# A change to a kernel

A Trainium2 kernel in raw Bass. Each change is traced through the code before it is run; then its result is given, and at the end why.

## The inputs

From the reference program:

~~~python
kernel_name = 'mk_adj_preln_d4_adj_r2_604ab9'
~~~

The reference program's inputs, by name, type and shape:

~~~text
x: float32 [4096, 128]
adj: float32 [4096, 4096]
L0_gnn_W: float32 [128, 128]
L0_gnn_b: float32 [128]
L0_gnn_gamma: float32 [128]
L0_gnn_beta: float32 [128]
L1_gnn_W: float32 [128, 128]
L1_gnn_b: float32 [128]
L2_gnn_W: float32 [128, 128]
L2_gnn_B: float32 [128]
L2_gnn_mu: float32 [1]
L2_gnn_sigma: float32 [1]
L3_gnn_weight: float32 [128, 128]
L3_gnn_bias: float32 [128]
~~~

## The kernel

This version passes the check below. Parts that the changes do not touch are left out, as marked.

~~~python
import concourse.bass as bass
from concourse import mybir
from contextlib import ExitStack
P = 128
N = 4096
PANEL = 512
NP = N // PANEL
B = PANEL // P
NBLK = N // P
TILE_SLOTS = 9
S_SLOTS = 3
KEEP_AT, USE_AT = (0, 2, 3, 5), (-8, -6, -5, -4)
ONES_AHEAD = 2
KEPT_LOAD_AHEAD = 9
Y_SLOTS = 2
MAIN_BANKS, CHAIN_BANKS, SMALL_BANKS = 3, 2, 3
ROW_SUMS_BANK = ("main", 1)
IN, L0, L1A, L1B, L2, L3 = "input", 0, 1, 2, 3, 4
# ... lines 19 to 24 left out
PARTED = (2, 3, 4, 5, 7)
HALVED_TILES = ((0, 0), (1, 1), (2, 2))
X_PAIR_BEHIND = {(0, 0): 1, (2, 4): 2, (4, 3): 3}
FIRST_ROW = ("norm 0 norm 1", "scale 0 transpose 0", "scale 1 support 0", "transpose 1 support 1", "", "", "bias 0 bias 1", "")
COLUMN_ORDERS = {2: "product 0 0 norm 2", 3: "product 2 0", 4: "scale 2 product 3 0", 5: "product 4 0 transpose 2",
                 7: ""}
# ... lines 31 to 37 stand in the diff
        "xxx..x..",
        ".x.x.xx.",
        "xx...xxx",
# ... lines 41 to 51 left out
STAGES = {
# ... lines 53 to 59 left out
MAKES = {("batch_norm", "scale"): (L1A, 2), (L1A, "dense"): (L1B, 2),
         (L1B, "support"): (L2, 2), (L2, "norm"): (L3, 1)}
def sweeps():
    up = range(NP)
    fresh_last = lambda i, rest: [*range(i - 1), *rest, *range(max(i - 1, 0), i)]
    rows = [(i, j, False, j <= i or early_layer0(i, j)) for i in up
            for j in ([0] if i == 1 else []) + fresh_last(i, range(NP - 1, i, -1))[:7 if i != 1 else 6] + [i]]
    parted = [t for t in rows if t[0] in PARTED and t[1] == 0]
    rows = [t for t in rows if t not in parted]
    rows[NP:NP] = parted
    l0 = [(i, j, True, False) for i in up for j in range(i + 1, NP) if not early_layer0(i, j)]
    l1a = [(i, j, True, False) for j in up for i in (0, 1)] + [(1, 0, False, True)]
    l1a += [(i, j, True, j < i) for i in range(2, NP) for j in fresh_last(i, range(i, NP))]
# ... lines 73 to 81 stand in the diff
                 first=False, last=False, operand=None, products=0, ready=None, stages=None,
                 norm=None, ev=None, ev_free=0, rows=None, rows_free=0, ht=None, ht_free=0, ht_e=None,
                 support=None, chain_count=0, main_count=0, n=None):
        self.kind, self.layer = kind, layer
        self.i, self.j, self.visit = i, j, visit
        self.k = k
        self.e, self.bank, self.bank_uses = e, bank, bank_uses
        self.bank_free = bank_free
        self.first, self.last = first, last
        self.operand, self.ready = operand, ready
        self.products, self.stages = products, stages
        self.norm = norm
        self.ev, self.ev_free = ev, ev_free
        self.rows, self.rows_free = rows, rows_free
        self.ht, self.ht_free, self.ht_e = ht, ht_free, ht_e
        self.support = support
        self.chain_count, self.main_count = chain_count, main_count
        self.n = n
        self.held = False
class Planner:
# ... lines 102 to 108 stand in the diff
        self.made_by, self.due, self.made = {}, {}, {}
        self.silu_norms = []
# ... lines 111 to 116 stand in the diff
    def small(self, kind, **fields):
        e = self.count["small"]
        self.count["small"] += 1
        return self.emit(kind, e=e, bank=e % SMALL_BANKS, bank_uses=e // SMALL_BANKS, **fields)
    def take(self, buffer):
        readers = self.readers[buffer]
        readers.append(None)
        n = len(readers) - 1
        return {buffer: n, buffer + "_free": readers[n - 2] + 1 if n >= 2 else 0}
    def stage(self, panel):
        _, what = panel.stages.pop(0)
        layer, i = panel.layer, panel.i
        if what == "dense":
# ... lines 130 to 136 stand in the diff
                self.count["biased"] += 1
                made_by = ("activated", s.biased)
            if layer == L1B:
# ... lines 140 to 151 left out
        elif what == "bn_apply":
            ev = self.take("ev")
            panel.ev, panel.ready = ev["ev"], ("bn_applied", i + 1)
            self.emit("bn_apply", i=i, **ev)
        elif what == "norm":
            s = self.emit("norm", layer=layer, i=i, norm=self.count["norm"], rows=None, e=None)
            self.count["norm"] += 1
            if layer == L1B:
                half = self.take("rows")
# ... lines 161 to 169 left out
            made_by = ("norm", s.norm)
# ... lines 171 to 190 left out
        if (layer, what) in MAKES:
# ... lines 192 to 194 left out
    def begin(self, layer, i, start, **fields):
        panel = Step("panel", layer=layer, i=i, stages=[(start + d, w) for d, w in STAGES[layer]], **fields)
        self.open.append(panel)
        return panel
# ... lines 199 to 201 left out
        def run(orders):
            words = orders.split()
            while words:
                what, i = words.pop(0), int(words.pop(0))
                if what == "product":
                    j = int(words.pop(0))
                    self.product(visit_of[i, j], L0, i, j, "spill" if i in PARTED and j == 0 else "chain")
                else:
                    assert inputs[i].stages[0][1] == what, (what, i)
                    self.stage(inputs[i])
        for i, j, _, _ in rows:
# ... lines 213 to 251 left out
        self.first_visits = len(self.visits)
    def run_due(self):
        for panel in self.open:
            while panel.stages and panel.stages[0][0] <= self.tick:
                self.stage(panel)
        self.open = [p for p in self.open if p.stages]
        ready = [t for t in self.late if self.due.get((t[1], t[3]), 1 << 30) <= self.tick]
        kept = [t for t in self.late if t[0] <= len(self.visits) - (HOLD)]
        if kept or ready:
            for t in ready + [t for t in kept if t not in ready]:
                self.late.remove(t)
                self.product(*t, "chain")
            self.run_due()
    def take_until(self, made, what):
        while what not in made:
            self.stage(next(panel for panel in self.open if panel.stages))
    def need(self, layer, j):
        self.take_until(self.made_by, (layer, j))
    def product(self, v, layer, i, j, kind):
        self.need(layer, j)
        key = (kind, layer, i)
        if key not in self.groups:
            taken = [g.bank for g in self.groups.values()]
            if kind == "spill":
                free = [("main", 0), ("main", MAIN_BANKS - 1)]
            else:
                free = [(kind, b) for b in range(MAIN_BANKS if kind == "main" else CHAIN_BANKS)]
# ... lines 279 to 284 stand in the diff
        g.products += 1
        last = g.products == self.size[key]
        if (layer, i, j) == (L3, NP - 1, NP - 1):
# ... lines 288 to 298 left out
        self.bank_user[g.bank] = (kind, n + 1)
        self.bank_used[g.bank] = k + 1
# ... lines 301 to 305 left out
        elif kind == "chain":
            self.emit("chain_evacuate", layer=layer, i=i, bank=g.bank, k=k, main_count=self.count["main"])
            self.made["partial", layer, i] = n + 1
            if (layer, i) == (L0, NP - 1):
                self.emit("degree_rows_load")
# ... lines 311 to 321 stand in the diff
        uses = [s for s in products if s.layer == L2]
        at = {}
        seeds, masks, freed, before = [], [], [], 0
# ... lines 325 to 327 left out
        def place(k, order, step):
            at.setdefault(k, []).append((order, step))
        for n, s in enumerate(keeps + uses):
            keep, slot = s.layer == L1A, n % S_SLOTS
            fields = dict(n=n, visit=s.visit, i=s.i, j=s.j)
            free = freed[n - S_SLOTS] if n >= S_SLOTS else (0, None)
            before = max(before, free[0])
            if keep or not kept_in_dram(s.i, s.j):
# ... lines 336 to 346 left out
                ready = ("masked", counts["masked"], counts["cleared"] if s.i == s.j else 0)
# ... lines 348 to 359 left out
            else:
# ... lines 361 to 363 left out
                step.free, step.stored = free[1], stored[s.i, s.j]
                place(before, n, step)
                ready = ("loaded", slot, slot_loads[slot])
# ... lines 367 to 378 stand in the diff
        self.steps = steps + due
# ... lines 380 to 387 stand in the diff
            v = self.visits[s.visit]
            if s.kind == "product":
                v.k = s.k + 1
# ... lines 391 to 394 left out
            elif s.kind == "row_part":
                v.parted = s.n + 1
            elif s.kind == "radial_mask":
                v.radial = s.ready[1]
# ... lines 399 to 409 stand in the diff
            visit.turn = turns[slot]
            if visit.before is not None:
                at = max(at, last[visit.before])
# ... lines 413 to 415 left out
        steps = [Step("load", visit=v) for v in loads.get(-1, [])]
# ... lines 417 to 419 left out
        self.steps = steps
    def run(self):
        all_sweeps = sweeps()
        for main, chain, tiles in all_sweeps:
            for i, j, m, ch in tiles:
                held = main == L0 and held_to_the_end(i)
                if chain == L0 and i in PARTED and j == 0:
                    self.size["spill", L0, i] = 1
                    continue
                for key, on in ((("main", main, i), m and not held), (("chain", chain, i), ch), (("chain", L0, i), held)):
                    self.size[key] = self.size.get(key, 0) + on
        for n, (main, chain, tiles) in enumerate(all_sweeps):
            if main == L1A:
                self.layer0_visits = len(self.visits)
            if chain == L0:
                self.first_sweep(tiles)
                continue
            if main == L1A:
                self.made["bias3"] = self.small("batch_norm").e
                for i in range(NP):
                    self.begin("batch_norm", i, self.tick + i)
                while (L1A, 0) not in self.made_by:
# ... lines 442 to 447 stand in the diff
                v = len(self.visits)
                self.visits.append(Step("visit", i=i, j=j))
                if m:
                    self.product(v, main, i, j, "chain" if main == L0 and held_to_the_end(i) else "main")
                if (main, i, j) == LAST_ROW_AFTER:
                    self.small("degree_rows")
                    self.product(self.last_row, L0, NP - 1, NP - 1, "chain")
                if ch:
                    if self.due.get((chain, j), 1 << 30) <= self.tick:
                        self.product(v, chain, i, j, "chain")
                    else:
                        self.late.append((v, chain, i, j))
                self.run_due()
# ... lines 461 to 466 stand in the diff
def graph_layers_kernel(nc, x_in, adj_in, w0, b0, gamma, beta, w1, b1, w2, b2, mu, sigma, w3, b3, out):
# ... lines 468 to 474 stand in the diff
        def sem(name):
            return ctx.enter_context(nc.semaphore(name))
        kept = nc.dram_tensor("kept_weights", [NP, NP, P, B, PANEL], fp32, kind="Internal").ap()
        degrees = nc.dram_tensor("degrees", [NBLK, P], fp32, kind="Internal").ap()
        tiles = sb("tiles", [P, TILE_SLOTS, B, PANEL])
# ... lines 480 to 482 left out
        operands = [sb("operand_a", [P, NBLK, P]), sb("operand_b", [P, NBLK, P])]
        partial = sb("partial", [P, NP, PANEL])
# ... lines 485 to 488 left out
        sums_t = sb("sums_t", [P, 2, PANEL])
        rows = sb("rows", [P, 2, B, P])
        rows_t = sb("rows_t", [P, 2, PANEL])
        silu = sb("silu", [P, 2, B, P])
# ... lines 493 to 499 left out
        radial = sb("radial", [P, 5])
        ident = sb("ident", [P, P])
        ones = sb("ones", [P, P])
# ... lines 503 to 523 left out
            return ctx.enter_context(nc.psum_tensor(name, [P, PANEL], fp32))
        flat = [b[:, n, :, :].rearrange("p b n -> p (b n)") for b in (silu, scratch) for n in range(2)]
        spilled = dict(zip(PARTED, [sums_t[:, 0, :], sums_t[:, 1, :]] + flat))
        banks = {("main", b): psum(f"main_{b}") for b in range(MAIN_BANKS)}
# ... lines 528 to 533 stand in the diff
        x_loaded = [sem(f"x_loaded_{n}") for n in range(NP // 2)]
        second_half_loaded = {v: sem(f"second_half_loaded_{v}") for v in HALVED_TILES}
        first_consts_loaded = sem("first_consts_loaded")
        consts_loaded = sem("consts_loaded")
        zeroed = sem("zeroed")
        consts_made = sem("consts_made")
        ones_added = sem("ones_added")
        support0_biased = sem("support0_biased")
        activated = sem("activated")
        products_done = sem("products_done")
        small_done = sem("small_done")
        small_taken = [sem(f"small_taken_{b}") for b in range(SMALL_BANKS)]
        main_taken = sem("main_taken")
        chain_taken = sem("chain_taken")
        rows_added = sem("rows_added")
        parts_made = sem("parts_made")
        spill_taken = sem("spill_taken")
# ... lines 551 to 560 left out
        normed = sem("normed")
# ... lines 562 to 577 left out
        exp_done = sem("exp_done")
        weights_masked = sem("weights_masked")
        diagonal_cleared = sem("diagonal_cleared")
# ... lines 581 to 586 stand in the diff
        dve_order = sem("dve_order")
        def on_all(v):
            return v.rearrange("(a n) -> a n", a=1).broadcast_to([P, P])
# ... lines 590 to 598 left out
        def wait_loaded(engine, v):
            engine.wait_ge(tile_loaded[visits[v].slot], 16 * visits[v].turn)
        def tile_of(v):
            slot = visits[v].slot
            return tiles[:, slot, :, :] if slot < TILE_SLOTS else weights[:, S_SLOTS - 1 - (slot - TILE_SLOTS), :, :]
# ... lines 604 to 627 left out
        def _(sp):
            def load_x(pair):
                pair_blocks = slice(2 * B * pair, 2 * B * pair + 2 * B)
                sp.dma_start(x[:, pair_blocks, :], x_in[:, pair_blocks, :]).then_inc(x_loaded[pair], 16)
            load_x(0)
            for s in steps:
                if s.kind == "load":
                    v = visits[s.visit]
                    if v.before is not None:
                        old = visits[v.before]
                        if old.k:
                            sp.wait_ge(products_done, old.k)
                        if old.added:
# ... lines 641 to 646 stand in the diff
                        halves = [(slice(0, 2), tile_loaded[v.slot]), (slice(2, 4), halved(s.visit))]
                    else:
                        halves = [(slice(0, 4), tile_loaded[v.slot])]
                    for part, loaded in halves:
                        sp.dma_start(tile_of(s.visit)[:, part, :], adj_in[v.i, v.j, :, part, :]).then_inc(loaded, 16)
                    if s.visit < FIRST_VISITS and (v.i, v.j) in X_PAIR_BEHIND:
                        load_x(X_PAIR_BEHIND[v.i, v.j])
                elif s.kind == "radial_load":
                    sp.wait_ge(weights_stored[s.stored[0]], 16 * s.stored[1])
                    wait_slot_free(sp, s.free)
                    sp.dma_start(weights[:, s.n % S_SLOTS, :, :], kept[s.i, s.j, :, :, :])\
                        .then_inc(weights_loaded[s.n % S_SLOTS], 16)
        @block.gpsimd
        def _(pool):
# ... lines 661 to 712 left out
        def _(act):
            order = [0]
            def then(ins):
                order[0] += 1
                ins.then_inc(act_order, 1)
                act.wait_ge(act_order, order[0])
# ... lines 719 to 724 left out
            for s in steps:
# ... lines 726 to 734 left out
                elif s.kind == "transpose":
                    if s.ht_free:
                        act.wait_ge(small_done, s.ht_free)
# ... lines 738 to 742 left out
                elif s.kind == "degrees":
                    act.wait_ge(folds_done, s.i + 1)
                    nc.scalar.activation(deg_in[:, blocks], row_sums[:, blocks], ACT.Copy, bias=DEG_EPS)
                    nc.scalar.activation(row_sum[:, blocks], row_sums[:, blocks], ACT.Copy).then_inc(sums_read, 1)
                    act.wait_ge(support0_biased, s.i + 1)
                    act.wait_ge(degree_ready, s.i + 1)
# ... lines 749 to 754 stand in the diff
                    wait_taken(act, s.e)
                    act.dma_start(degrees[:, :], degree_line).then_inc(degrees_stored, 16)
                elif s.kind == "spill":
                    act.wait_ge(products_done, s.k + 1)
                    nc.scalar.activation(spilled[s.i], banks[s.bank][:, :], ACT.Copy).then_inc(spill_taken, 1)
                elif s.kind == "degree_rows_load":
                    act.wait_ge(products_done, max(v.k for v in visits[:FIRST_VISITS] if v.slot > TILE_SLOTS))
# ... lines 762 to 765 left out
                elif s.kind == "scale":
# ... lines 767 to 775 left out
                    for b in range(HALF if first_half_first(s) else 0, B):
                        to = rows[:, s.rows % 2, b, :] if s.layer == IN else operand_of[L1A][:, B * s.i + b, :]
# ... lines 778 to 780 left out
                elif s.kind == "bn_apply":
# ... lines 782 to 784 left out
                    if s.i == 0:
                        nc.scalar.activation(sums_t[:, s.ev % 2, 0:HALF * P], partial[:, s.i, 0:HALF * P], ACT.Relu,
                                             scale=bn_affine[:, 0:1], bias=bn_affine[:, 2:3]).then_inc(first_applied, 1)
                        nc.scalar.activation(sums_t[:, s.ev % 2, HALF * P:PANEL], partial[:, s.i, HALF * P:PANEL], ACT.Relu,
                                             scale=bn_affine[:, 0:1], bias=bn_affine[:, 2:3]).then_inc(bn_applied, 1)
# ... lines 790 to 840 left out
        def _(dve):
            order = [0]
            def then(ins):
                order[0] += 1
                ins.then_inc(dve_order, 1)
                dve.wait_ge(dve_order, order[0])
# ... lines 847 to 895 left out
            for s in steps:
# ... lines 897 to 946 left out
                elif s.kind == "layer0_evacuate":
                    part = partial[:, s.i, :]
# ... lines 949 to 967 left out
                elif s.kind == "batch_norm":
                    dve.wait_ge(layer0_out, NP)
# ... lines 970 to 976 left out
                    nc.vector.tensor_scalar(bn_affine[:, 2:3], bn_affine[:, 1:2], bn_rstd[:, :], col_vec[:, 1:2],
                                            ALU.mult, ALU.add).then_inc(bn_affine_ready, 1)
                    dve.wait_ge(small_done, s.e + 1)
                    then(nc.vector.tensor_copy(radial[:, 0:2], small[s.bank][:, P:P + 2]))
                    then(nc.vector.reciprocal(radial[:, 2:3], radial[:, 0:1]))
# ... lines 982 to 987 stand in the diff
                        dve.wait_ge(small_done, s.ev_free)
                    to = sums_t[:, s.ev % 2, :]
                    if ends_by_halves(s.layer, s.i):
                        dve.wait_ge(chain_taken, s.chain_count)
                        nc.vector.tensor_tensor(to[:, 0:HALF * P], banks[s.bank][:, 0:HALF * P],
                                                partial[:, s.i, 0:HALF * P], ALU.add).then_inc(last_half_ready, 1)
                        nc.vector.tensor_tensor(to[:, HALF * P:PANEL], banks[s.bank][:, HALF * P:PANEL],
                                                partial[:, s.i, HALF * P:PANEL], ALU.add).then_inc(main_taken, 1)
                    elif s.chain_count:
                        dve.wait_ge(chain_taken, s.chain_count)
                        nc.vector.tensor_tensor(to, banks[s.bank][:, :], partial[:, s.i, :], ALU.add)\
                            .then_inc(main_taken, 1)
                    else:
                        nc.vector.tensor_copy(to, banks[s.bank][:, :]).then_inc(main_taken, 1)
# ... lines 1002 to 1037 left out
                elif s.kind == "dense" and ends_by_halves(s.layer, s.i):
                    dve.wait_ge(stored[s.result % 2], 16 * (s.result // 2))
                    for half, e in ((range(0, HALF), s.e_first), (range(HALF, B), s.e)):
                        dve.wait_ge(small_done, e + 1)
                        for b in half:
                            n = B * s.i + b
                            last = nc.vector.scalar_tensor_tensor(
# ... lines 1045 to 1047 left out
                elif s.kind == "dense" and s.layer == L3:
# ... lines 1049 to 1055 left out
                    for b in range(B):
                        n = B * s.i + b
                        last = nc.vector.scalar_tensor_tensor(
# ... lines 1059 to 1075 left out
                elif s.kind == "radial_mask":
                    dve.wait_ge(exp_done, s.m + 1)
                    nc.vector.scalar_tensor_tensor(
                        out=weights[:, s.n % S_SLOTS, :, :], in0=tile_of(s.visit), scalar=CUTOFF,
                        in1=recips[:, s.m % Y_SLOTS, :, :], op0=ALU.is_lt, op1=ALU.mult).then_inc(weights_masked, 1)
        @block.tensor
        def _(pe):
            def wait_operand(made_by):
                what, n = made_by
                if what == "small":
                    wait_taken(pe, n)
                elif what == "activated":
                    pe.wait_ge(activated, n + 1)
                elif what == "norm":
                    pe.wait_ge(normed, n + 1)
            def wait_sums(ready):
# ... lines 1092 to 1097 stand in the diff
            pe.wait_ge(first_consts_loaded, 32)
            for s in steps:
                if s.bank_uses:
                    pe.wait_ge(small_taken[s.bank], s.bank_uses)
                if s.kind == "product":
                    if s.layer == L2:
                        wait_weights(pe, s.ready)
                        moving = weights[:, s.n % S_SLOTS, :, :]
                    else:
                        wait_loaded(pe, s.visit)
                        if halved(s.visit):
                            pe.wait_ge(halved(s.visit), 16)
                        moving = tile_of(s.visit)
                    if s.layer == L3 and s.i == s.j:
                        pe.wait_ge(ones_added, B * s.ones)
                    by_half = s.layer == L1A and s.first and s.i == s.j == 0
                    if not by_half:
                        wait_operand(s.operand)
                    group, evacuations = s.bank_free
# ... lines 1117 to 1123 stand in the diff
                            pe.wait_ge(operand0_ready, B * s.operand[1] + b + 1)
                        if by_half and b < HALF:
                            pe.wait_ge(first_scaled, b + 1)
                        elif by_half and b == HALF:
# ... lines 1128 to 1133 stand in the diff
                    for b in range(HALF):
                        last = nc.tensor.matmul(small[s.bank][:, b * P:b * P + P],
                                                sums_t[:, s.ev % 2, b * P:b * P + P],
                                                w_sb[:, 3, :], start=True, stop=True)
                    last.then_inc(small_done, 1)
                elif s.kind == "dense":
# ... lines 1140 to 1146 stand in the diff
                    pe.wait_ge(first_applied, 1)
                    for b in range(HALF):
                        last = nc.tensor.transpose(small[s.bank][:, b * P:b * P + P],
                                                   sums_t[:, s.ev % 2, b * P:b * P + P], ident[:, :])
                    last.then_inc(small_done, 1)
                elif s.kind == "untranspose":
                    wait_sums(s.ready)
# ... lines 1154 to 1156 left out
                    last.then_inc(small_done, 1)
                elif s.kind == "transpose":
                    pe.wait_ge(normed, s.norm + 1)
# ... lines 1160 to 1189 left out
def kernel(**inputs):
# ... lines 1191 to 1196 left out
    for name in _INS:
# ... lines 1198 to 1203 left out
        args.append(nc.dram_tensor(f"in_{name}_dram", a.shape, _mybir.dt.from_np(a.dtype), kind="ExternalInput").ap())
    for i, (shape, dtype) in enumerate(_OUTS):
        dt = _mybir.dt.from_np(_np.dtype(dtype))
        args.append(nc.dram_tensor(f"out_{i}_dram", shape, dt, kind="ExternalOutput").ap())
# ... lines 1208 to 1211 left out
~~~

## The check

Each version is built for the chip and then run in the instruction-level simulator with its race detector on. The run must end, and the outputs must be finite and agree with the reference within bounds. A version can fail by a data race, a semaphore race, a deadlock, NaN or inf, wrong values, a read of memory that it has not written, or a refusal by the build. The simulator fills memory that was never written with NaN and refuses most reads of bytes that still belong to an earlier tile.

## Change 1, to the kernel above

~~~diff
--- before.py
+++ after.py
@@ -31,7 +31,10 @@
 SECOND_ROW = ("", "product 5 0 support 2", "", "product 7 0", "", "", "", "")
 INPUT_ORDERS = {1: ("norm",), 3: ("scale",), 5: ("transpose",), 6: ("support",)}
 LN_SLOTS = 8
-LAST_BUT_ONE = (NP - 1, NP - 2)
+IN_THE_LAST_SWEEP = ((NP - 1, NP - 2), (1, 0), (5, 4))
+SQUARES = ((0, 0), (0, 1), (0, 2), (0, 3), (1, 2), (1, 3), (2, 2), (2, 3))
+F_HALF = P // 2
+TOP, BOTTOM = slice(0, F_HALF), slice(F_HALF, P)
 KEPT = ("x..x..x.",
         "x...x...",
         "xxx.x...",
@@ -73,9 +76,8 @@
     turn = [(1, 1), (2, 2), (0, 0), (1, 0), (2, 1), (2, 0)]
     turn += [(i, j) for i in range(3, NP) for j in fresh_last(i, [i])]
     l1b = [(NP - 1 - i, NP - 1 - j, True, j < i) for i, j in turn]
-    l2 = [(i, j, True, j < i and (i, j) != LAST_BUT_ONE) for i, j in turn]
-    l3 = [(i, j, True, False) for i in up for j in range(i, NP)]
-    l3[-1:-1] = [(*LAST_BUT_ONE, True, False)]
+    l2 = [(i, j, True, j < i and (i, j) not in IN_THE_LAST_SWEEP) for i, j in turn]
+    l3 = [(i, j, True, False) for i, j in ((2, 2), (2, 3), (3, 3), (6, 6), (6, 7), (7, 6), (7, 7))]
     return [(None, L0, rows), (L0, None, l0), (L1A, L1B, l1a), (L1B, L2, l1b), (L2, L3, l2), (L3, None, l3)]
 class Step:
     def __init__(self, kind, layer=None, i=0, j=0, visit=None, k=None, e=None, bank=None, bank_uses=0, bank_free=None,
@@ -102,7 +104,7 @@
     def __init__(self):
         self.steps, self.visits = [], []
         self.tick = 0
-        self.count = dict.fromkeys(["product", "main", "chain", "spill", "small", "norm", "first_norms", "result", "biased"], 0)
+        self.count = dict.fromkeys(["product", "main", "chain", "spill", "small", "norm", "first_norms", "result", "biased", "form", "combined"], 0)
         self.readers = {"ev": [], "rows": [], "ht": []}
         self.open = []
         self.late = []
@@ -111,6 +113,7 @@
         self.row_adds, self.row_visit = 0, None
         self.groups, self.bank_user, self.bank_used = {}, {}, {}
         self.size = {}
+        self.added, self.dense_of = {}, {}
     def emit(self, kind, **fields):
         self.steps.append(Step(kind, **fields))
         return self.steps[-1]
@@ -130,7 +133,11 @@
             e_first = self.small("dense_first", layer=layer, i=i, ev=panel.ev).e if ends_by_halves(layer, i) else None
             s = self.small("dense", layer=layer, i=i, ev=panel.ev, ready=panel.ready)
             s.e_first = e_first
-            self.readers["ev"][panel.ev] = s.e
+            s.y = panel.y if panel.ev is None else None
+            if panel.ev is None:
+                self.dense_of[i] = s.e
+            else:
+                self.readers["ev"][panel.ev] = s.e
             made_by = ("small", s.e)
             if layer in (L1A, L1B):
                 s.biased = self.count["biased"]
@@ -279,6 +286,8 @@
             if kind == "chain" and layer == L0:
                 free += [("main", MAIN_BANKS - 1)]
             free = [b for b in free if b not in taken]
+            if (kind, layer) == ("main", L3):
+                free = [self.plain_bank[i]]
             bank = min(free, key=lambda b: (b[0] != kind, self.bank_used.get(b, 0)))
             self.groups[key] = Step("group", bank=bank, products=0, bank_free=self.bank_user.get(bank, (kind, 0)))
         g = self.groups[key]
@@ -311,11 +320,155 @@
                 self.emit("layer0_evacuate", i=i, chain_count=n + 1)
         elif layer == L0:
             self.emit("layer0_evacuate", i=i, bank=g.bank, k=k, chain_count=self.made["partial", layer, i])
+        elif layer == L3 and i in (2, 3):
+            self.emit("early_evacuate", i=i, bank=g.bank, k=k, chain_count=self.made["partial", layer, i])
+            self.added[i] = n + 1
         else:
             ev = self.take("ev")
             self.emit("main_evacuate", layer=layer, i=i, bank=g.bank, k=k,
                       chain_count=self.made.get(("partial", layer, i), 0), **ev)
             self.begin(layer, i, self.tick, ready=("main", n), **ev)
+    def last_sweep(self):
+        self.last_visits = len(self.visits)
+        mains = sorted([("main", b) for b in range(MAIN_BANKS)], key=lambda b: self.bank_used.get(b, 0))
+        self.square_banks = [mains[1], ("chain", 0), ("chain", 1), mains[2]]
+        self.plain_bank = {2: mains[0], 3: mains[2], 6: mains[0], 7: mains[1]}
+        squares = []
+        for n, (i, j) in enumerate(SQUARES):
+            q = Step("square", i=i, j=j)
+            q.first = n == 0 or SQUARES[n - 1][0] != i
+            q.last = n == len(SQUARES) - 1 or SQUARES[n + 1][0] != i
+            q.order = sorted({s[0] for s in SQUARES}).index(i)
+            q.forms = {}
+            squares.append(q)
+        halves = {}
+        def visit(i, j):
+            self.visits.append(Step("visit", i=i, j=j))
+            return len(self.visits) - 1
+        def plain(i, j):
+            self.product(visit(i, j), L3, i, j, "main")
+            self.run_due()
+        def half_forms(j):
+            if j not in halves:
+                self.need(L3, 2 * j)
+                self.need(L3, 2 * j + 1)
+                halves[j] = len(halves)
+                s = self.emit("half_forms", j=j)
+                s.operands = [self.made_by[L3, 2 * j], self.made_by[L3, 2 * j + 1]]
+                s.k = self.last_l2
+        def form(q, to, of):
+            f = self.count["form"]
+            self.count["form"] += 1
+            s = self.emit("tile_form", i=q.i, j=q.j)
+            s.f, s.to, s.of = f, q.tiles[to], q.tiles[of]
+            s.tiles = [s.to, s.of]
+            s.after = q.k[2] if to == "b" else q.k[1]
+            s.formed = max(q.forms.get(to, 0), q.forms.get(of, 0))
+            s.ones = q.ones if q.i == q.j else 0
+            s.square = q
+            q.forms[to] = f + 1
+        def pair(part, first, last, parts, tiles, forms, q):
+            bank = self.square_banks[part - 1]
+            s = self.emit("pair", i=q.i, j=q.j, k=self.count["product"], bank=bank, first=first, last=last,
+                          bank_free=self.bank_user.get(bank, ("main", 0)))
+            s.part, s.parts, s.tiles, s.forms = part, parts, tiles, forms
+            s.halves = max(halves[x.j] for x in (p[2] for p in parts)) + 1
+            s.operands = [self.made_by[L3, 2 * x.j + h] for x in (p[2] for p in parts) for h in (0, 1)]
+            s.square = q
+            self.count["product"] += 1
+            self.tick += 1
+            if last:
+                self.bank_user[bank] = ("square", 4 * q.order + part)
+                self.bank_used[bank] = s.k + 1
+            return s.k
+        def combine(q, part):
+            i = q.i
+            if part == 1:
+                q.y, q.y_free, q.evs = [("silu", 0), ("silu", 1)], 0, [None, None]
+                if q.order == 1:
+                    takes = [self.take("ev"), self.take("ev")]
+                    q.evs = [t["ev"] for t in takes]
+                    q.y = [("ev", t["ev"] % 2) for t in takes]
+                    q.y_free = max(t["ev_free"] for t in takes)
+                elif q.order == 2:
+                    q.y_free = max(self.dense_of.values()) + 1
+            s = self.emit("combine", i=i, k=q.k.get(part))
+            s.part, s.order, s.y, s.y_free = part, q.order, q.y, q.y_free
+            s.partials = [self.made.get(("partial", L3, 2 * i + h), 0) for h in (0, 1)]
+            s.added = max(self.added.get(2 * i + h, 0) for h in (0, 1))
+            if part in (3, 5):
+                h = part // 4
+                self.count["combined"] += 1
+                p = self.begin(L3, 2 * i + h, self.tick, ready=("combined", self.count["combined"]), ev=q.evs[h])
+                p.y = q.y[h]
+        def first(n):
+            q = squares[n]
+            half_forms(q.j)
+            rows, columns = (2 * q.i, 2 * q.i + 1), (2 * q.j, 2 * q.j + 1)
+            q.tiles = {"a": visit(rows[0], columns[0])}
+            q.tiles["d"] = visit(rows[1], columns[1])
+            q.tiles["c"] = visit(rows[0], columns[1])
+            q.tiles["b"] = visit(rows[1], columns[0])
+            q.ones = 0
+            q.k = {1: pair(1, q.first, q.last, [("top", "d", q, "-a2-b2"), ("bottom", "a", q, "b1-b2")],
+                           [q.tiles["a"], q.tiles["d"]], 0, q)}
+            form(q, "a", "c")
+            form(q, "c", "d")
+            if n + 1 < len(squares):
+                half_forms(squares[n + 1].j)
+            if q.last:
+                combine(q, 1)
+            self.run_due()
+        def third_form(n):
+            form(squares[n], "d", "a")
+        def second(n):
+            q = squares[n]
+            q.k[2] = pair(2, q.first, q.last, [("top", "c", q, "a2-a1"), ("bottom", "b", q, "a1+b1")],
+                          [q.tiles["c"], q.tiles["b"]], q.forms["c"], q)
+            form(q, "b", "d")
+            if q.last:
+                combine(q, 2)
+            self.run_due()
+        def third(n):
+            q = squares[n]
+            q.k[3] = pair(3, q.first, q.last, [("top", "d", q, "a1+b2"), ("bottom", "a", q, "b2")],
+                          [q.tiles["d"], q.tiles["a"]], q.forms["d"], q)
+            if n + 1 < len(squares):
+                third_form(n + 1)
+            if q.last:
+                combine(q, 3)
+            self.run_due()
+        def fourth(n):
+            q, other = squares[n], squares[n - 1]
+            q.k[4] = pair(4, other.first, q.last, [("top", "b", other, "a1"), ("bottom", "b", q, "a1")],
+                          [other.tiles["b"], q.tiles["b"]], max(other.forms["b"], q.forms["b"]), q)
+            if q.last:
+                combine(q, 4)
+            self.run_due()
+            return q.last
+        half_forms(0)
+        plain(2, 2)
+        first(0)
+        third_form(0)
+        plain(2, 3)
+        plain(3, 3)
+        open_sum = None
+        for n in range(len(squares)):
+            if n + 1 < len(squares):
+                first(n + 1)
+            if open_sum is not None:
+                combine(open_sum, 5)
+                open_sum = None
+            second(n)
+            third(n)
+            if n == len(squares) - 1:
+                plain(6, 6)
+            if n % 2 and fourth(n):
+                open_sum = squares[n]
+        plain(6, 7)
+        combine(open_sum, 5)
+        plain(7, 6)
+        plain(7, 7)
     def radial_steps(self):
         products = [s for s in self.steps if s.kind == "product"]
         keeps = [s for s in products if s.layer == L1A and kept_in_dram(s.i, s.j)]
@@ -367,12 +520,23 @@
             if not keep:
                 s.n, s.ready = n, ready
                 freed.append((s.k, ("used", s.k + 1)))
-        for n, s in enumerate(s for s in products if s.layer == L3 and s.i == s.j):
-            s.ones = n + 1
-            place(s.k - ONES_AHEAD, -1, Step("add_ones", visit=s.visit, i=s.i, j=s.j))
+        n = 0
+        for s in self.steps:
+            if s.kind == "product" and s.layer == L3 and s.i == s.j:
+                diagonals = [(s.visit, s.i)]
+            elif s.kind == "pair" and s.part == 1 and s.i == s.j:
+                diagonals = [(s.square.tiles["a"], 2 * s.i), (s.square.tiles["d"], 2 * s.i + 1)]
+            else:
+                continue
+            for visit, i in diagonals:
+                n += 1
+                place(s.k - ONES_AHEAD, -1, Step("add_ones", visit=visit, i=i, j=i))
+            s.ones = n
+            if s.kind == "pair":
+                s.square.ones = n
         steps, due = [], []
         for s in self.steps:
-            if s.kind == "product":
+            if s.kind in ("product", "pair"):
                 steps += due
                 due = [step for _, step in sorted(at.get(s.k, []), key=lambda t: t[0])]
             steps.append(s)
@@ -380,8 +544,18 @@
     def tile_loads(self):
         first, last = {}, {}
         for v in self.visits:
-            v.k = v.radial = v.added = v.parted = 0
+            v.k = v.radial = v.added = v.parted = v.formed = 0
         for t, s in enumerate(self.steps):
+            if s.kind in ("pair", "tile_form"):
+                for visit in s.tiles:
+                    v = self.visits[visit]
+                    if s.kind == "pair":
+                        v.k = s.k + 1
+                    else:
+                        v.formed = s.f + 1
+                    first.setdefault(visit, t)
+                    last[visit] = t
+                continue
             uses_tile = s.kind in ("row_add", "row_part", "radial_seed", "radial_newton", "radial_mask", "add_ones") or s.kind == "product" and s.layer != L2
             if not uses_tile:
                 continue
@@ -399,11 +573,22 @@
             first.setdefault(s.visit, t)
             last[s.visit] = t
         loads, at = {}, -1
+        last_weights = {s.n % S_SLOTS: s for s in self.steps if s.kind == "product" and s.layer == L2}
         in_slot, turns = [None] * (TILE_SLOTS + S_SLOTS), [0] * (TILE_SLOTS + S_SLOTS)
-        for v, visit in enumerate(self.visits):
+        step_of = {s.k: t for t, s in enumerate(self.steps) if s.kind in ("product", "pair")}
+        for v in range(self.all_visits):
+            visit = self.visits[v]
             if v not in first:
                 continue
-            slots = range(TILE_SLOTS + (S_SLOTS if v < self.first_visits else v < self.layer0_visits))
+            if v == self.last_visits:
+                for n, s in last_weights.items():
+                    used = Step("visit")
+                    used.k, used.radial, used.added, used.parted, used.formed = s.k + 1, 0, 0, 0, 0
+                    in_slot[TILE_SLOTS + S_SLOTS - 1 - n] = len(self.visits)
+                    last[len(self.visits)] = step_of[s.k]
+                    self.visits.append(used)
+            wide = v < self.first_visits or v >= self.last_visits
+            slots = range(TILE_SLOTS + (S_SLOTS if wide else v < self.layer0_visits))
             slot = min(slots, key=lambda n: -1 if in_slot[n] is None else last[in_slot[n]])
             visit.slot, visit.before = slot, in_slot[slot]
             turns[slot] += 1
@@ -442,6 +627,10 @@
                     self.run_due()
                     self.tick += 1
             self.run_due()
+            if main == L3:
+                self.last_l2 = max(s.k for s in self.steps if s.kind == "product" and s.layer == L2)
+                self.last_sweep()
+                continue
             for i, j, m, ch in tiles:
                 if (main, i, j) == (L0, 2, NP - 1):
                     self.emit("layer3_degrees")
@@ -461,6 +650,7 @@
         while self.open or self.late:
             self.tick += 1
             self.run_due()
+        self.all_visits = len(self.visits)
         self.radial_steps()
         self.tile_loads()
         return self.steps, self.visits
@@ -468,7 +658,8 @@
     fp32, bf16 = mybir.dt.float32, mybir.dt.bfloat16
     ACT = mybir.ActivationFunctionType
     ALU = mybir.AluOpType
-    steps, visits = Planner().run()
+    planner = Planner()
+    steps, visits = planner.run()
     with ExitStack() as ctx:
         def sb(name, shape):
             return ctx.enter_context(nc.sbuf_tensor(name, shape, fp32))
@@ -528,6 +719,22 @@
         banks.update({("chain", b): psum(f"chain_{b}") for b in range(CHAIN_BANKS)})
         small = [psum(f"small_{b}") for b in range(SMALL_BANKS)]
         row_sums = banks[ROW_SUMS_BANK][:, 0:NBLK]
+        square_banks = [banks[b] for b in planner.square_banks]
+        flat_silu = [silu[:, n, :, :].rearrange("p b n -> p (b n)") for n in range(2)]
+        spare = [rows[:, n, :, :].rearrange("p b n -> p (b n)") for n in range(2)]
+        FORMS = ("-a2-b2", "a2-a1", "a1+b1", "a1+b2")
+        def half_form(j, name):
+            if name == "b1-b2":
+                return rows_t[:, j // 2, 2 * P * (j % 2):2 * P * (j % 2) + 2 * P].rearrange("p (b n) -> p b n", b=B)
+            if name in FORMS:
+                n = 2 * (len(FORMS) * j + FORMS.index(name))
+                return operands[0][:, n:n + 2, :].rearrange("p r (c n) -> p (r c) n", c=2)
+            panel = 2 * j + int(name[1]) - 1
+            return operands[1][:, B * panel:B * panel + B, TOP if name[0] == "a" else BOTTOM]
+        def sums_buffer(y):
+            return flat_silu[y[1]] if y[0] == "silu" else sums_t[:, y[1], :]
+        def sums_of(s):
+            return sums_buffer(s.y if s.ev is None else ("ev", s.ev % 2))
         def by_block(ap):
             return ap.rearrange("p (b n) -> p b n", b=B)
         tile_loaded = [sem(f"tile_loaded_{s}") for s in range(TILE_SLOTS + S_SLOTS)]
@@ -581,6 +788,11 @@
         weights_stored = [sem(f"weights_stored_{s}") for s in range(S_SLOTS)]
         weights_loaded = [sem(f"weights_loaded_{s}") for s in range(S_SLOTS)]
         stored = [sem("stored_0"), sem("stored_1")]
+        tiles_formed = sem("tiles_formed")
+        half_forms_made = sem("half_forms_made")
+        square_taken = sem("square_taken")
+        halves_copied = sem("halves_copied")
+        combined = sem("combined")
         stored_last = sem("stored_last")
         last_half_ready = sem("last_half_ready")
         act_order = sem("act_order")
@@ -641,6 +853,8 @@
                             sp.wait_ge(rows_added, old.added)
                         if old.parted:
                             sp.wait_ge(parts_made, old.parted)
+                        if old.formed:
+                            sp.wait_ge(tiles_formed, old.formed)
                         if old.radial:
                             sp.wait_ge(weights_masked, old.radial)
                     if halved(s.visit):
@@ -749,6 +963,19 @@
                     for n in range(B * s.i, B * s.i + B):
                         nc.scalar.activation(operand_of[L0][:, n, :], support0[:, n, :], ACT.Copy, scale=d0[:, n:n + 1])\
                             .then_inc(operand0_ready, 1)
+                elif s.kind == "combine" and s.part == 3:
+                    act.wait_ge(products_done, s.k + 1)
+                    if s.order:
+                        act.wait_ge(square_taken, 4 * s.order)
+                    nc.scalar.activation(spare[0][TOP, :], square_banks[2][BOTTOM, :], ACT.Copy).then_inc(halves_copied, 1)
+                elif s.kind == "combine" and s.part == 4:
+                    act.wait_ge(products_done, s.k + 1)
+                    if s.order:
+                        act.wait_ge(combined, 2 * s.order)
+                    nc.scalar.activation(spare[1][TOP, :], square_banks[3][BOTTOM, :], ACT.Copy).then_inc(halves_copied, 1)
+                    act.wait_ge(square_taken, 4 * s.order + 4)
+                    nc.scalar.activation(spare[1][BOTTOM, :], spare[1][TOP, :], ACT.Copy, scale=-1.0)\
+                        .then_inc(halves_copied, 1)
                 elif s.kind == "degree_rows":
                     nc.scalar.activation(degree_line, small[s.bank][0:NBLK, 0:P], ACT.Copy)\
                         .then_inc(small_taken[s.bank], 1)
@@ -982,6 +1209,74 @@
                     then(nc.vector.tensor_scalar(radial[:, 3:4], radial[:, 1:2], radial[:, 1:2], -2.0, ALU.mult, ALU.mult))
                     nc.vector.reciprocal(radial[:, 4:5], radial[:, 3:4]).then_inc(radial_ready, 1)
                     nc.vector.tensor_copy(bias3[:, :], small[s.bank][:, 0:P]).then_inc(small_taken[s.bank], 1)
+                elif s.kind == "early_evacuate":
+                    dve.wait_ge(products_done, s.k + 1)
+                    dve.wait_ge(chain_taken, s.chain_count)
+                    nc.vector.tensor_tensor(partial[:, s.i, :], banks[s.bank][:, :], partial[:, s.i, :], ALU.add)\
+                        .then_inc(main_taken, 1)
+                elif s.kind == "half_forms":
+                    dve.wait_ge(products_done, s.k + 1)
+                    for _, n in s.operands:
+                        dve.wait_ge(normed, n + 1)
+                    a1, b1, a2, b2 = [half_form(s.j, name) for name in ("a1", "b1", "a2", "b2")]
+                    nc.vector.scalar_tensor_tensor(out=half_form(s.j, "-a2-b2"), in0=a2, scalar=-1.0, in1=b2,
+                                                   op0=ALU.mult, op1=ALU.subtract)
+                    nc.vector.tensor_tensor(half_form(s.j, "b1-b2"), b1, b2, ALU.subtract)
+                    nc.vector.tensor_tensor(half_form(s.j, "a2-a1"), a2, a1, ALU.subtract)
+                    nc.vector.tensor_tensor(half_form(s.j, "a1+b1"), a1, b1, ALU.add)
+                    nc.vector.tensor_tensor(half_form(s.j, "a1+b2"), a1, b2, ALU.add).then_inc(half_forms_made, 1)
+                elif s.kind == "tile_form":
+                    dve.wait_ge(products_done, s.after + 1)
+                    for visit in s.tiles:
+                        wait_loaded(dve, visit)
+                    if s.square.ones:
+                        dve.wait_ge(ones_added, B * s.square.ones)
+                    if s.formed:
+                        dve.wait_ge(tiles_formed, s.formed)
+                    nc.vector.tensor_tensor(tile_of(s.to), tile_of(s.to), tile_of(s.of), ALU.add).then_inc(tiles_formed, 1)
+                elif s.kind == "combine":
+                    y1, y2 = [sums_buffer(y) for y in s.y]
+                    bank1, bank2, bank3, bank4 = square_banks
+                    mine, own = partial[:, 2 * s.i, :], partial[:, 2 * s.i + 1, :]
+                    taken = 4 * s.order
+                    if s.part < 5:
+                        dve.wait_ge(products_done, s.k + 1)
+                    if s.part == 1:
+                        if s.y_free:
+                            dve.wait_ge(small_done, s.y_free)
+                        if max(s.partials):
+                            dve.wait_ge(chain_taken, max(s.partials))
+                        if s.added:
+                            dve.wait_ge(main_taken, s.added)
+                        if s.partials[0]:
+                            then(nc.vector.tensor_tensor(y1, bank1[:, :], mine, ALU.add))
+                        else:
+                            then(nc.vector.tensor_copy(y1, bank1[:, :]))
+                        if s.partials[1]:
+                            nc.vector.tensor_tensor(y2[TOP, :], own[TOP, :], bank1[TOP, :], ALU.subtract).then_inc(square_taken, 1)
+                        else:
+                            nc.vector.tensor_scalar(y2[TOP, :], bank1[TOP, :], -1.0, None, ALU.mult).then_inc(square_taken, 1)
+                    elif s.part == 2:
+                        if s.partials[1]:
+                            nc.vector.tensor_tensor(y2[BOTTOM, :], bank2[BOTTOM, :], own[BOTTOM, :], ALU.add)
+                        else:
+                            nc.vector.tensor_copy(y2[BOTTOM, :], bank2[BOTTOM, :])
+                        nc.vector.tensor_tensor(y1[TOP, :], y1[TOP, :], bank2[TOP, :], ALU.add).then_inc(square_taken, 1)
+                    elif s.part == 3:
+                        dve.wait_ge(halves_copied, 3 * s.order + 1)
+                        nc.vector.tensor_tensor(y1[BOTTOM, :], y1[BOTTOM, :], bank3[BOTTOM, :], ALU.add)
+                        nc.vector.tensor_tensor(spare[0][TOP, :], bank3[TOP, :], spare[0][TOP, :], ALU.subtract)\
+                            .then_inc(square_taken, 1)
+                        dve.wait_ge(square_taken, taken + 3)
+                        nc.vector.tensor_tensor(y1[TOP, :], y1[TOP, :], spare[0][TOP, :], ALU.add).then_inc(combined, 1)
+                    elif s.part == 4:
+                        dve.wait_ge(halves_copied, 3 * s.order + 2)
+                        then(nc.vector.tensor_tensor(spare[1][TOP, :], spare[1][TOP, :], spare[0][TOP, :], ALU.subtract))
+                        nc.vector.tensor_tensor(spare[1][TOP, :], bank4[TOP, :], spare[1][TOP, :], ALU.add)\
+                            .then_inc(square_taken, 1)
+                    else:
+                        dve.wait_ge(halves_copied, 3 * s.order + 3)
+                        nc.vector.tensor_tensor(y2, y2, spare[1], ALU.add).then_inc(combined, 1)
                 elif s.kind == "main_evacuate":
                     dve.wait_ge(products_done, s.k + 1)
                     if s.ev_free:
@@ -1092,6 +1387,8 @@
                 what, n = ready
                 if what == "main":
                     pe.wait_ge(main_taken, n + 1)
+                elif what == "combined":
+                    pe.wait_ge(combined, n)
                 else:
                     pe.wait_ge(bn_applied, n)
             pe.wait_ge(consts_made, CONSTS_MADE)
@@ -1117,7 +1414,7 @@
                     if s.first and s.bank == ROW_SUMS_BANK:
                         pe.wait_ge(sums_read, NP)
                     if s.first and evacuations:
-                        pe.wait_ge({"main": main_taken, "chain": chain_taken, "spill": spill_taken}[group], evacuations)
+                        pe.wait_ge({"main": main_taken, "chain": chain_taken, "spill": spill_taken, "square": square_taken}[group], evacuations)
                     bank = banks[s.bank]
                     for b in range(B):
                         if s.layer == L0:
@@ -1128,6 +1425,26 @@
                             wait_operand(s.operand)
                         last = nc.tensor.matmul(bank[:, :], operand_of[s.layer][:, B * s.j + b, :], moving[:, b, :],
                                                 start=s.first and b == 0, stop=s.last and b == B - 1)
+                    last.then_inc(products_done, 1)
+                elif s.kind == "pair":
+                    pe.wait_ge(half_forms_made, s.halves)
+                    for made_by in s.operands:
+                        wait_operand(made_by)
+                    for visit in s.tiles:
+                        wait_loaded(pe, visit)
+                    if s.forms:
+                        pe.wait_ge(tiles_formed, s.forms)
+                    elif s.square.ones:
+                        pe.wait_ge(ones_added, B * s.square.ones)
+                    group, evacuations = s.bank_free
+                    if s.first and evacuations:
+                        pe.wait_ge({"main": main_taken, "chain": chain_taken, "square": square_taken}[group], evacuations)
+                    bank = banks[s.bank]
+                    for b in range(B):
+                        for half, tile, q, name in s.parts:
+                            last = nc.tensor.matmul(bank[TOP if half == "top" else BOTTOM, :], half_form(q.j, name)[:, b, :],
+                                                    tile_of(q.tiles[tile])[:, b, :],
+                                                    start=s.first and b == 0, stop=s.last and b == B - 1)
                     last.then_inc(products_done, 1)
                 elif s.kind == "dense_first":
                     pe.wait_ge(last_half_ready, 1)
@@ -1140,7 +1457,7 @@
                     wait_sums(s.ready)
                     for b in range(HALF if s.e_first is not None else 0, B):
                         last = nc.tensor.matmul(small[s.bank][:, b * P:b * P + P],
-                                                sums_t[:, s.ev % 2, b * P:b * P + P],
+                                                sums_of(s)[:, b * P:b * P + P],
                                                 w_sb[:, 3 if s.layer == L3 else 1, :], start=True, stop=True)
                     last.then_inc(small_done, 1)
                 elif s.kind == "untranspose_first":
~~~

### Trace

1. Hunks in order.
- Constants: `IN_THE_LAST_SWEEP`, `SQUARES`, `TOP`/`BOTTOM`.
- `sweeps`: tiles (1,0), (5,4) and (7,6) leave the L3 chain, and `l3` keeps seven plain tiles.
- Planner: new counters, `dense_of`, `added`, fixed `plain_bank`, `early_evacuate`, and `last_sweep`, which emits `half_forms`, `tile_form`, `pair`, `combine`.
- `radial_steps`: `add_ones` for pair diagonals.
- `tile_loads`: `formed`, with weight slots reused as tile slots.
- Kernel: views into `operands[0]`, `rows_t`, `rows`, `silu`; five semaphores; ACT, DVE, PE and SP code.

2. Is every L3 tile covered once? The squares cover rows 0,1 against columns 0–7, rows 2,3 against columns 4–7, and rows 4,5 against columns 4–7. Plain tiles give (2,2), (2,3), (3,3), (6,6), (6,7), (7,6), (7,7). The chain keeps j < i except (1,0), (5,4), (7,6). (3,2) stays in the chain, and (1,0) and (5,4) lie in squares (0,0) and (2,2). There is no gap or double.

3. Is the algebra right? Tiles are a=T00, c=T01, b=T10, d=T11, and the forms run a+=c, c+=d, d+=a, b+=d. `third_form(n)` is emitted in `third(n-1)`, before `second(n)`, so b becomes a+b+c+d.
- Part 1: top -d(a2+b2), bottom a(b1-b2).
- Part 2: top (c+d)(a2-a1), bottom b(a1+b1), with b still plain.
- Part 3: top (a+c+d)(a1+b2), bottom (a+c)b2.
- y1 bottom is a·b1+c·b2.
- `spare[0]` is (a+c+d)a1+d·b2; added to y1 top it leaves a·a1+c·a2.
- `spare[1]` top is b·a1-d·b2; y2 top becomes b·a1+d·a2.
- The negated copy makes y2 bottom b·b1+d·b2.
The values are exact up to rounding; the fourth part sums both halves of bank 4, which pairs an even and an odd square.

4. Are the operand views in range? `n = 2*(4*j+idx)` reaches 30, and `n:n+2` ends at 32 of NBLK=32. Two rows of 128 split by c=2 give [P,4,64]. `rows_t` gets 256 columns at `256*(j % 2)`. Matmul output is 64 partitions starting at 0 or 64, both legal column tiles, K=128.

5. Do the top and bottom starts clear each other? Both use `start=s.first and b == 0` in one bank. The Trainium skill, PSUM page, says that on trn2 a first matmul clears bits in the written bank over the written 32-partition quadrants. Top owns quadrants 0–1, bottom 2–3, so neither clears the other. Part 4 at n=3 has `other.first` False and accumulates onto n=1.

6. Are old contents dead? `half_forms` does `dve.wait_ge(products_done, s.k + 1)` with `s.k = self.last_l2`, so L2 reads of the other operand buffer end first, and the L1B supports that read `rows_t` precede those products on PE. The `operand_of` table is left out. `silu` is first written at `first(3)`, after `half_forms(3)` has waited for the norms of panels 6 and 7. Whether the L3 result buffer shares `silu` is in left-out lines.

7. Tile forms. `form(a,c)` waits `q.k[1]`, the pair that read a. `form(c,d)` follows the read of c and itself reads and overwrites c in place, with no wait on `tiles_formed` between them. `form(d,a)` waits `tiles_formed` for a. `form(b,d)` waits `q.k[2]` and d's form. Pair 2 waits c's form, pair 3 d's, pair 4 the greater of two b forms. Diagonal squares 0 and 6 use `s.square.ones`, filled by `radial_steps` before the kernel is generated; the emission-time `q.ones = 0` is not what DVE reads.

8. Same-engine DVE reads after writes in `combine`. y1 of part 1 goes through `then`. Part 3 waits `square_taken, taken + 3` before reading `spare[0]`, which also covers y1 top of part 2 and y2 bottom, since VectorE is strict FIFO. Part 4's first subtract uses `then`; its second counts `square_taken` to `taken+4`, which ACT awaits before the negated copy. Part 5 awaits `halves_copied` 3·order+3. Counts for order 1: ACT part 3 waits 4, copies to 4; part 4 waits `combined` 2, copies to 5 and 6; DVE waits 4, 5, 6. These agree.

9. Could ACT and DVE meet in one PSUM bank? The PSUM page makes any same bank × quadrant pair a collision. DVE touches bank 3 and bank 4 only after the matching `halves_copied`, so no overlap occurs. PE refills after `("square", 4*order+part)`: square 4 waits 1, 2, 3, and pair 4 at n=5 waits 4. Parts increment in order 1–4; part 5 adds none, so the late part 5 does not disturb it.

10. Could a cycle form? At n=4 `first(5)` emits part 1 of order 1 before part 5 of order 0; the former uses ev buffers, the latter `silu`. `spare[1]` is refilled only after `combined` 2, emitted earlier than that ACT copy. Order 2 rewrites `silu` after the `dense_of` count of rows 0 and 1. Row 1's panel begins in iteration 4, several ticks before `first(7)`; the exact L3 delays are left out. Row 6 takes ev after row 2's dense, similarly spaced.

11. Tile slots. At `first(n+1)` at most 4+4+1 square tiles are live, against 12 slots. Weight slot n maps to tile slot 11-n in both `tile_of` and `last_weights`; the stand-in visit carries the last product's `k`, so SP waits for it. `turns` continues per slot, so `tile_loaded` targets stay right. SP also waits `old.formed`.

12. Plain banks. `plain_bank[3]` is bank 4 of the squares, and pair 4 at n=1 takes its `bank_user` ("main", count), incremented by `early_evacuate`. Row 7 reuses bank 1 with ("square", 9), awaited on `square_taken`. Squares use the chain banks; a late chain group would be untracked, but at row 7 the columns 0–5 rest on L2 rows finished earlier, and three plain products precede `second(0)`.

13. Weighing: no fault was established. The riskiest access is the reuse of `spare[1]` and `silu`, closed by `act.wait_ge(combined, 2 * s.order)` and `s.y_free`. Residual risk lies in left-out stage delays and the result buffer. The forecast is a pass.

Verdict before the run: it passes the check (chance of passing: 77 in 100).

### Result

The version failed with a data race.

~~~text
RaceCondition: Single-core race (core 0)
READ(partial) without proper synchronization with prior op WRITE(partial) which is Activation instruction #459, but this READ is only synchronized with Activation instructions through #456.
Prior Instruction I-1876 : ACT Activation wait:S[main_taken]>=27 out=[dt.float32@partial_set+2560:[[4096, 128], [1, 512]]] in=[dt.float32@chain_0_set:[[512, 128], [1, 512]], 0, 1, 0] func=ActivationFunctionType.Copy  update:S[chain_taken]++1
Current Instruction I-3385 : DVE TensorTensor wait:S[chain_taken]>=17 out=[dt.float32@sums_t_set+512:[[1024, 128], [1, 512]]] in=[dt.float32@main_0_set:[[512, 128], [1, 512]], dt.float32@partial_set+2560:[[4096, 128], [1, 512]]] op=AluOpType.add  update:S[main_taken]++1
~~~

## Trying a fix

The DVE read is `main_evacuate` of L2 row 5: offset 2560 is panel 5 of `partial`, and `chain_taken` 17 counts 8 L0 groups, 7 of L1B and L2 rows 6 and 5. ACT's copy awaits `main_taken` 27, which fits the L3 chain of row 5, emitted when L2 rows 0-4 had been evacuated. `turn` visits row 5 as 0, 1, 2, 3, 5, 4. `IN_THE_LAST_SWEEP` removes (5,4) from the chain in `l2`, so the group closes at (5,3), before main product (5,4), and overwrites the partial L2 needs. The repair must close the chain last. Waiting longer on ACT could block its radial work, so visits (5,3) and (5,4) trade places in `l2` only. Row 1 has no L3 chain, row 7 no L2 partial; both are safe.

~~~diff
--- before.py
+++ after.py
@@ -77,5 +77,6 @@
     turn += [(i, j) for i in range(3, NP) for j in fresh_last(i, [i])]
     l1b = [(NP - 1 - i, NP - 1 - j, True, j < i) for i, j in turn]
-    l2 = [(i, j, True, j < i and (i, j) not in IN_THE_LAST_SWEEP) for i, j in turn]
+    chain_last = {(5, 3): (5, 4), (5, 4): (5, 3)}
+    l2 = [(i, j, True, j < i and (i, j) not in IN_THE_LAST_SWEEP) for i, j in [chain_last.get(t, t) for t in turn]]
     l3 = [(i, j, True, False) for i, j in ((2, 2), (2, 3), (3, 3), (6, 6), (6, 7), (7, 6), (7, 7))]
     return [(None, L0, rows), (L0, None, l0), (L1A, L1B, l1a), (L1B, L2, l1b), (L2, L3, l2), (L3, None, l3)]
~~~

Row 5 now ends at (5,3), whose main product and evacuation are emitted before its chain product, so `main_count` becomes 28 and ACT waits for the read. L2 operands for columns 3 and 4 should both exist long before. The `KEPT` row marks neither column, so the radial pattern likely stays alike, though tile slots and placements shift slightly. The last sweep lies beyond the failure and could hide a second fault, the main remaining risk. Chance of passing: 75 in 100.

The patched version passed the check.

The pass bears out the reordering: the repaired `l2` and the last sweep behind it both ran clean, though the patched version was not run on a chip. The patch cures the fault. All three tiles stay out of the L3 chain. In the unpatched change row 5's chain could close two visits before its main group; with the patch both end at (5, 3), the main group first. That the radial pattern stays alike was a guess at left-out lines. No other printed row needs mending.

## Why change 1 failed

The rule comes from the kernel's own layout: one panel of `partial` carries a row's L2 chain sum and then its L3 chain sum, and ACT waits only for the evacuations already counted when `chain_evacuate` was emitted. Before the change (5, 4) ended both groups of row 5, and `run` emits a visit's main product before its chain product, so L2's evacuation was counted first.

A chip would likely be harmed (not run): by the code, no wait keeps the old sum until its reader.

The trace in hindsight. Step 1 was wrong that (7, 6) leaves the L3 chain with this change: `LAST_BUT_ONE` had already kept it out. Step 2 checked that every L3 tile is covered once, but not when the shortened chain ends. Step 12 came near with "a late chain group would be untracked": it considered a group ending late in a PSUM bank, not one ending early and overwriting `partial`. No step asked who still needs `partial[:, 5, :]` at `chain_evacuate`, and so step 13's "no fault was established" rested on the new buffers.

The printed code shows it: `fresh_last(5, [5])` gives the column order, and `l1b` gives row 5 a live L2 chain. The exclusion in row 7 is harmless because its tiles in `l1b` come from i = 0, where `j < i` never holds. The patched version leaves `turn` and `l1b` as they were and passes with that one row of `l2` reordered.

To carry over. When tiles are dropped from one accumulation chain of a sweep, find for each affected row the new last tile, and check that its evacuation still follows the last reader of the buffer it overwrites, including the count captured in its wait.
